# A change to a kernel

A Trainium2 kernel in Tile. Each change is traced through the code before it is run; then its result is given, and at the end why.

## The inputs

From the reference program:

~~~python
kernel_name = 'mk_conv_preact_d2_conv_nchw512_769f76'
~~~

The reference program's inputs, by name, type and shape:

~~~text
x: float32 [2, 512, 64, 64]
L0_conv_dw_w: float32 [512, 1, 3, 3]
L0_conv_dw_b: float32 [512]
L0_conv_ln_g: float32 [512]
L0_conv_ln_b: float32 [512]
L0_conv_off_w: float32 [512, 288]
L0_conv_off_b: float32 [288]
L0_conv_mask_w: float32 [512, 144]
L0_conv_mask_b: float32 [144]
L0_conv_in_w: float32 [512, 512]
L0_conv_in_b: float32 [512]
L0_conv_out_w: float32 [512, 512]
L0_conv_out_b: float32 [512]
L1_conv_Wq: float32 [64, 512]
L1_conv_Wk: float32 [64, 512]
L1_conv_Wv: float32 [512, 512]
L1_conv_align_w: float32 [64]
L1_conv_Wfc: float32 [512, 512]
L1_conv_bfc: float32 [512]
L1_conv_gamma: float32 [512]
L1_conv_beta: float32 [512]
~~~

## The kernel

This version passes the check below. Parts that the changes do not touch are left out, as marked.

~~~python
from collections import deque
from contextlib import ExitStack
import concourse.bass as bass
import concourse.tile as tile
from concourse import mybir
from concourse.masks import make_identity
from concourse._compat import with_exitstack
F32 = mybir.dt.float32
I32 = mybir.dt.int32
AF = mybir.ActivationFunctionType
ALU = mybir.AluOpType
AX = mybir.AxisListType
PSUM = bass.MemoryType.PSUM
DRAM = bass.MemoryType.DRAM
P = 128
NB = 2
C = 512
KB = C // P
H = W = 64
S = H * W
WP = W + 2
NPOS = WP * WP
XPL = 4420
G = 16
CG = C // G
NP = 9
GP = G * NP
CH = 512
NCH = S // CH
ROWS = CH // W
NT = S // P
NQ = NPOS // P
QLAST = NQ * P
CORNERS = (0, 1, WP, WP + 1)
DQ = 64
RND = 12582912.0
EPS = 1e-5
@with_exitstack
def general_path(ctx: ExitStack, tc: tile.TileContext, t_in: dict, out: bass.AP):
# ... lines 40 to 42 left out
    const = ctx.enter_context(tc.tile_pool(name="const", bufs=1))
    dram = ctx.enter_context(tc.tile_pool(name="dram", bufs=1, space=DRAM))
    tables = [dram.tile([NPOS * G, 4 * CG], F32, name=f"table{n}") for n in range(NB)]
    x1_d = [dram.tile([NCH, P, KB, CH], F32, name=f"x1_{n}") for n in range(NB)]
    c0_d = dram.tile([NCH, P, KB, CH], F32, name="c0")
    def load(name, shape, src=None, pool=const):
        t = pool.tile(shape, F32, name=f"{name}_sb")
        nc.sync.dma_start(t, t_in[name] if src is None else src)
        return t
    def load_w(name, cols, pool):
        return load(name, [P, KB, cols], t_in[name].rearrange("(kb p) m -> p kb m", p=P), pool)
    gmat = load("gmat", [P, P])
    ident = const.tile([P, P], F32, name="ident")
    make_identity(nc, ident)
    eps = const.tile([P, 1], F32, name="eps")
    nc.vector.memset(eps, EPS)
    stats2 = [const.tile([P, KB, NCH, 6], F32, name=f"stats2_{n}") for n in range(NB)]
    def group_norm(mv, k, small, psum):
        p1 = psum.tile([P, CH], F32, tag="st", name="gn_p1")
        nc.tensor.matmul(p1[:, : 2 * k], gmat, mv.rearrange("p k s -> p (k s)"), start=True, stop=True)
        gm = small.tile([P, k, 2], F32, name=f"gn_gm{k}")
        nc.vector.tensor_copy(gm.rearrange("p k s -> p (k s)"), p1[:, : 2 * k])
        d = small.tile([P, k], F32, name=f"gn_d{k}")
        nc.vector.tensor_sub(d, mv[:, :, 0], gm[:, :, 0])
        nc.vector.tensor_mul(d, d, d)
        p2 = psum.tile([P, CH], F32, tag="st", name="gn_p2")
        nc.tensor.matmul(p2[:, :k], gmat, d, start=True, stop=True)
        var = small.tile([P, k], F32, name=f"gn_var{k}")
        nc.vector.tensor_add(var, gm[:, :, 1], p2[:, :k])
        nc.scalar.activation(var, var, AF.Sqrt, bias=eps)
        sc = small.tile([P, k], F32, name=f"gn_sc{k}")
        nc.vector.reciprocal(sc, var)
        bi = small.tile([P, k], F32, name=f"gn_bi{k}")
        nc.vector.scalar_tensor_tensor(bi, gm[:, :, 0], -1.0, sc, ALU.mult, ALU.mult)
        return sc, bi
    with ExitStack() as l0:
        wp = l0.enter_context(tc.tile_pool(name="l0w", bufs=1))
        big = l0.enter_context(tc.tile_pool(name="l0big", bufs=4))
        cv = l0.enter_context(tc.tile_pool(name="l0conv", bufs=2))
        gp = l0.enter_context(tc.tile_pool(name="l0gather", bufs=4))
        sm = l0.enter_context(tc.tile_pool(name="l0small", bufs=2))
        ps = l0.enter_context(tc.tile_pool(name="l0ps", bufs=2, space=PSUM))
        xp = wp.tile([P, KB, XPL], F32, name="xp")
        for kb in range(KB):
# ... lines 87 to 104 left out
        ones = wp.tile([P, P], F32, name="ones_c")
        nc.vector.memset(ones, 1.0 / C)
        def build_table(n):
            for kb in range(KB):
                raw = []
                st = sm.tile([P, 8, 6], F32, name="gn_st")
                for h in range(2):
                    t = big.tile([P, S // 2], F32, tag="big", name="xraw")
# ... lines 113 to 116 left out
                mv = sm.tile([P, 1, 2], F32, name="gn_mv")
# ... lines 118 to 128 left out
            if QLAST < NPOS:
                z = sm.tile([(NPOS - QLAST) * G, 4 * CG], F32, name="zeros")
                nc.vector.memset(z, 0.0)
                nc.sync.dma_start(rows[QLAST * G :, :], z)
            for k in range(NQ):
                quad = big.tile([P, G, 4, CG], F32, tag="big", name="quad")
                for j, d in enumerate(CORNERS):
                    pq = ps.tile([P, C], F32, tag="mm", bufs=4, name="pq")
# ... lines 137 to 151 left out
        feats = {}
        def features(n, ch):
            a = cv.tile([P, KB, CH], F32, tag="conv", name="conv")
            for kb in range(KB):
                acc = a[:, kb, :].rearrange("p (r c) -> p r c", c=W)
                img = xp[:, kb, :NPOS].rearrange("p (r c) -> p r c", c=WP)
                for tap in range(9):
                    r0 = ch * ROWS + tap // 3
                    src = img[:, r0 : r0 + ROWS, tap % 3 : tap % 3 + W]
                    wt = dw_w[:, kb, tap : tap + 1]
                    if tap == 0:
                        nc.vector.tensor_scalar(acc, src, wt, dw_b[:, kb : kb + 1], ALU.mult, ALU.add)
                    else:
                        nc.vector.scalar_tensor_tensor(acc, src, wt, acc, ALU.mult, ALU.add)
                yield
            def mean_over_c(src):
                p = ps.tile([P, CH], F32, tag="st", name="p_mean")
                for kb in range(KB):
                    nc.tensor.matmul(p, ones, src[:, kb, :], start=(kb == 0), stop=(kb == KB - 1))
                return p
            mu = mean_over_c(a)
            nc.vector.tensor_sub(a, a, mu.unsqueeze(1).to_broadcast([P, KB, CH]))
            f = cv.tile([P, KB, CH], F32, tag="feat", name="feat")
            nc.scalar.activation(f, a, AF.Square)
            yield
            var = mean_over_c(f)
            rstd = sm.tile([P, CH], F32, name="rstd", bufs=1)
            nc.scalar.activation(rstd, var, AF.Sqrt, bias=eps)
            nc.vector.reciprocal(rstd, rstd)
            yield
            nc.vector.tensor_mul(a, a, rstd.unsqueeze(1).to_broadcast([P, KB, CH]))
            for kb in range(KB):
                nc.scalar.activation(
                    f[:, kb, :], a[:, kb, :], AF.Gelu,
                    bias=ln_b[:, kb : kb + 1], scale=ln_g[:, kb : kb + 1],
                )
            feats[n, ch] = f
            yield
        points = {}
        def sampling(n, t):
            f = feats[n, t // 4]
            cols = slice((t % 4) * P, (t % 4 + 1) * P)
            po = ps.tile([P, C], F32, tag="mm", bufs=4, name="po")
# ... lines 195 to 198 left out
            xy = sm.tile([P, 2 * GP], F32, name="xy")
# ... lines 200 to 203 left out
            m = sm.tile([P, G, NP], F32, name="m")
# ... lines 205 to 207 left out
            r = sm.tile([P, 2 * GP], F32, name="r")
# ... lines 209 to 211 left out
            pos = sm.tile([P, GP], F32, name="pos", bufs=1)
            nc.vector.scalar_tensor_tensor(pos, r[:, GP:], float(WP), r[:, :GP], ALU.mult, ALU.add)
            idx = sm.tile([P, GP], I32, name="idx")
            nc.vector.scalar_tensor_tensor(idx, pos, float(G), gidx, ALU.mult, ALU.add)
            yield
            sx = sm.tile([P, G], F32, name="sx")
# ... lines 218 to 224 left out
            wt = sm.tile([P, GP, 4], F32, name="wt")
            lo = sm.tile([P, GP], F32, name="lo", bufs=1)
            hi = sm.tile([P, GP], F32, name="hi", bufs=1)
# ... lines 228 to 236 left out
        def step(queue):
            while queue:
                try:
                    next(queue[0])
                    return
                except StopIteration:
                    queue.popleft()
        def drain(queue):
            while queue:
                step(queue)
# ... lines 247 to 250 left out
        for n in range(NB):
            for t in range(NT):
                ch, sub = divmod(t, 4)
                if sub == 0:
                    res = big.tile([P, KB, CH], F32, tag="big", name="res")
                    nc.sync.dma_start(res, x_v[n, :, :, ch * CH : (ch + 1) * CH])
                    dT = big.tile([P, KB, CH], F32, tag="big", name="dT")
# ... lines 258 to 265 left out
                acc = sm.tile([P, G, CG], F32, name="acc")
                for g in range(G):
                    v = gp.tile([P, NP, 4 * CG], F32, name="v")
# ... lines 269 to 282 left out
                pt = ps.tile([P, KB, P], F32, tag="tr", name="p_tr")
# ... lines 284 to 286 left out
                if sub == 3:
                    for cb in range(KB):
                        py = ps.tile([P, C], F32, tag="mm", bufs=4, name="py")
# ... lines 290 to 304 left out
    with ExitStack() as l1:
        xc = l1.enter_context(tc.tile_pool(name="xc", bufs=10))
        bnp = l1.enter_context(tc.tile_pool(name="bnp", bufs=1))
        gamma = load("L1_conv_gamma", [P, KB], None, bnp)
        beta = load("L1_conv_beta", [P, KB], None, bnp)
        bst = bnp.tile([P, KB, NB * NCH, 6], F32, name="bst")
        last = []
        with ExitStack() as at:
            aw = at.enter_context(tc.tile_pool(name="l1w", bufs=1))
            kv = at.enter_context(tc.tile_pool(name="l1kv", bufs=1))
            wk2 = at.enter_context(tc.tile_pool(name="l1work", bufs=2))
            ps = at.enter_context(tc.tile_pool(name="l1ps", bufs=2, space=PSUM))
# ... lines 317 to 321 left out
            ones = aw.tile([P, P], F32, name="ones_k")
            nc.vector.memset(ones, 1.0)
            nmz = aw.tile([P, 4, DQ + 1], F32, name="nmz")
            nc.vector.memset(nmz, 0.0)
            wv = xc.tile([P, KB, C], F32, tag="xc", name="wv")
            nc.sync.dma_start(wv, t_in["L1_conv_Wv"].rearrange("(kb p) m -> p kb m", p=P))
            wc = aw.tile([P, KB, C], F32, name="wc")
            for cb in range(KB):
                pw = ps.tile([P, C], F32, tag="mm", name="pw")
# ... lines 331 to 336 left out
            for n in range(NB):
                mv = wk2.tile([P, KB, 2], F32, name="mv2")
# ... lines 339 to 341 left out
                kT = kv.tile([DQ + 1, S], F32, name="kT")
                nc.vector.memset(kT[DQ : DQ + 1, :], 1.0)
                vt = kv.tile([P, S // P, C], F32, name="vt")
                xs = []
                for ch in range(NCH):
                    xt = xc.tile([P, KB, CH], F32, tag="xc", name="xt")
# ... lines 348 to 354 left out
                    pk = ps.tile([P, CH], F32, tag="mm", name="pk")
# ... lines 356 to 360 left out
                    for sub in range(4):
                        pv = ps.tile([P, C], F32, tag="av", bufs=4, name="pv")
# ... lines 363 to 368 left out
                def queries(qb):
                    pq = ps.tile([P, CH], F32, tag="mm", name="pq")
# ... lines 371 to 374 left out
                    q = wk2.tile([DQ + 1, CH], F32, name="q")
                    nc.scalar.activation(q[:DQ, :], pq[:DQ, :], AF.Tanh)
                    nc.vector.tensor_scalar(q[:DQ, :], q[:DQ, :], al, None, ALU.mult)
                    mx = wk2.tile([P, 4, NCH], F32, name="mx")
                    for qi in range(4):
                        for j in range(NCH):
                            pm = ps.tile([P, CH], F32, tag="mm", name="pm")
# ... lines 382 to 387 left out
                    pn = ps.tile([P, CH], F32, tag="mm", name="pn")
# ... lines 389 to 393 left out
                for qb in range(NCH):
                    qn = queries(qb + 1) if qb + 1 < NCH else None
                    av = [ps.tile([P, CH], F32, tag="av", bufs=4, name=f"av{cb}") for cb in range(KB)]
                    tot = wk2.tile([P, CH], F32, name="tot", bufs=1)
                    def probs(kt):
                        pS = ps.tile([P, CH], F32, tag="st", name="pS")
                        nc.tensor.matmul(pS, kT[:, kt * P : (kt + 1) * P], q, start=True, stop=True)
                        e = wk2.tile([P, CH], F32, name="e", bufs=3)
                        nc.scalar.activation(e, pS, AF.Exp)
                        if kt == 0:
                            nc.vector.tensor_copy(tot, e)
                        else:
                            nc.vector.tensor_add(tot, tot, e)
                        return e
# ... lines 408 to 416 left out
                    pr = ps.tile([P, CH], F32, tag="mm", name="pr")
                    nc.tensor.matmul(pr, ones, tot, start=True, stop=True)
                    rin = wk2.tile([P, CH], F32, name="rin", bufs=1)
                    nc.vector.reciprocal(rin, pr)
                    ct = xc.tile([P, KB, CH], F32, tag="xc", name="ct")
                    for cb in range(KB):
                        nc.vector.tensor_mul(ct[:, cb, :], av[cb], rin)
                        pf = ps.tile([P, CH], F32, tag="mm", name="pf")
# ... lines 425 to 438 left out
        fin = l1.enter_context(tc.tile_pool(name="fin", bufs=4))
        bmv = bnp.tile([P, KB, 2], F32, name="bmv")
        for kb in range(KB):
            nc.vector.bn_aggr(bmv[:, kb, :], bst[:, kb, :, :].rearrange("p a b -> p (a b)"))
        bsc = bnp.tile([P, KB], F32, name="bsc")
# ... lines 444 to 446 left out
        bsh = bnp.tile([P, KB], F32, name="bsh")
        nc.vector.tensor_mul(bsh, bmv[:, :, 0], bsc)
        nc.vector.tensor_sub(bsh, beta, bsh)
        for n in reversed(range(NB)):
            for ch in range(NCH):
                xr = fin.tile([P, KB, CH], F32, name="xr")
                nc.sync.dma_start(xr, x1_d[n][ch])
                if n + 1 < NB:
                    ct = fin.tile([P, KB, CH], F32, name="cr")
# ... lines 456 to 465 left out
WIN = W + 4
PR, PC = 4, 8
SY, SX = PR + 4, PC + 4
SN = SY * SX
PX = W // PC
SEL0 = (PR - 1) * SX + PC - 1
NW = 25
NSEQ = NB * NCH
SUM_MAX = 1e20
SCORE_MAX = 40.0
@with_exitstack
def kernel_body(ctx: ExitStack, tc: tile.TileContext, t_in: dict, out: bass.AP):
    nc = tc.nc
    keep = ctx.enter_context(tc.tile_pool(name="keep", bufs=1))
    far = keep.tile([P, NSEQ], F32, name="far")
    sums = keep.tile([P, 2, 4 * G], F32, name="sums")
    nc.vector.memset(sums, 1.0)
    window_path(tc, t_in, out, far, sums)
    with tc.tile_pool(name="flag", bufs=1) as fp, tc.tile_pool(name="flagps", bufs=1, space=PSUM) as fps:
        ident = fp.tile([P, P], F32, name="ident_f")
        make_identity(nc, ident)
        om1 = fp.tile([P, 1], F32, name="om1")
        nc.vector.tensor_reduce(om1, far, AX.X, ALU.max)
        nc.vector.tensor_scalar(om1, om1, 0.0, 2.0, ALU.is_gt, ALU.mult)
        sm1 = fp.tile([P, 1], F32, name="sm1")
# ... lines 491 to 496 left out
        pt = fps.tile([1, P], F32, name="pt_f")
        nc.tensor.transpose(pt, om1, ident)
        om2 = fp.tile([1, 1], F32, name="om2")
        nc.vector.tensor_reduce(om2, pt, AX.X, ALU.max)
        al = fp.tile([DQ, 2], F32, name="al_f")
# ... lines 502 to 504 left out
        pa = fps.tile([1, 1], F32, name="pa_f")
        nc.tensor.matmul(pa, al[:, 1:2], al[:, 0:1], start=True, stop=True)
        nc.vector.tensor_max(om2, om2, pa)
        beyond = keep.tile([1, 1], I32, name="beyond")
# ... lines 509 to 514 left out
def window_path(ctx: ExitStack, tc: tile.TileContext, t_in: dict, out: bass.AP, far: bass.AP, sums: bass.AP):
# ... lines 516 to 518 left out
    const = ctx.enter_context(tc.tile_pool(name="wconst", bufs=1))
    dram = ctx.enter_context(tc.tile_pool(name="wdram", bufs=1, space=DRAM))
    x1_d = [dram.tile([NCH, P, KB, CH], F32, name=f"wx1_{n}") for n in range(NB)]
    c0_d = dram.tile([NCH, P, KB, CH], F32, name="wc0")
    def load(name, shape, src=None, pool=const):
        t = pool.tile(shape, F32, name=f"{name}_sb")
        nc.sync.dma_start(t, t_in[name] if src is None else src)
        return t
    def load_w(name, cols, pool):
        return load(name, [P, KB, cols], t_in[name].rearrange("(kb p) m -> p kb m", p=P), pool)
    gmat = load("gmat", [P, P])
    ident = const.tile([P, P], F32, name="ident")
    make_identity(nc, ident)
    eps = const.tile([P, 1], F32, name="eps")
    nc.vector.memset(eps, EPS)
    stats2 = [const.tile([P, KB, NCH, 6], F32, name=f"stats2_{n}") for n in range(NB)]
    def group_norm_steps(mv, k, small, psum, result):
        p1 = psum.tile([P, CH], F32, tag="mm", name="gn_p1")
        nc.tensor.matmul(p1[:, : 2 * k], gmat, mv.rearrange("p k s -> p (k s)"), start=True, stop=True)
        yield
        gm = small.tile([P, k, 2], F32, name=f"gn_gm{k}")
        nc.vector.tensor_copy(gm.rearrange("p k s -> p (k s)"), p1[:, : 2 * k])
        d = small.tile([P, k], F32, name=f"gn_d{k}")
# ... lines 542 to 544 left out
        p2 = psum.tile([P, CH], F32, tag="mm", name="gn_p2")
        nc.tensor.matmul(p2[:, :k], gmat, d, start=True, stop=True)
        yield
        var = small.tile([P, k], F32, name=f"gn_var{k}")
# ... lines 549 to 551 left out
        sc = small.tile([P, k], F32, name=f"gn_sc{k}")
        nc.vector.reciprocal(sc, var)
        bi = small.tile([P, k], F32, name=f"gn_bi{k}")
        nc.vector.scalar_tensor_tensor(bi, gm[:, :, 0], -1.0, sc, ALU.mult, ALU.mult)
        result += [sc, bi]
    def group_norm(mv, k, small, psum):
        result = []
        for _ in group_norm_steps(mv, k, small, psum, result):
            pass
        return result
    with ExitStack() as l0:
        wp = l0.enter_context(tc.tile_pool(name="w0w", bufs=1))
        io = l0.enter_context(tc.tile_pool(name="w0io", bufs=1))
        cv = l0.enter_context(tc.tile_pool(name="w0conv", bufs=1))
        sm = l0.enter_context(tc.tile_pool(name="w0small", bufs=1))
        ps = l0.enter_context(tc.tile_pool(name="w0ps", bufs=4, space=PSUM))
        xt_d = [dram.tile([WIN, WIN, C], F32, name=f"xt_{n}") for n in range(NB)]
        aw_d = [dram.tile([4 * P, CH], F32, name=f"aw_{i}") for i in range(2)]
        xn = wp.tile([P, KB, ROWS + 2, W], F32, name="xn")
        bt = wp.tile([P, G, 2 * PX, PR * PC], F32, name="bt")
        awT = [wp.tile([P, G, CH // 2], F32, name=f"awT{h}") for h in range(2)]
        img = [t.rearrange("p g q -> p (g q)") for t in awT]
        img += [bt.rearrange("p g q d -> p (g q d)")[:, h * S : (h + 1) * S] for h in range(2)]
        for kb in range(KB):
            for h in range(2):
                eng = nc.sync if h else nc.scalar
                eng.dma_start(img[kb][:, h * (S // 2) : (h + 1) * (S // 2)], x_v[0, :, kb, h * (S // 2) : (h + 1) * (S // 2)])
        in_w = load_w("L0_conv_in_w", C, wp)
        in_b = load("L0_conv_in_b", [P, C], t_in["L0_conv_in_b"].partition_broadcast(P), wp)
# ... lines 581 to 584 left out
        om_w = wp.tile([P, KB, 3, NP, G], F32, name="om_w_pg")
        om_b = wp.tile([P, 3, NP, G], F32, name="om_b_pg")
        om_w0 = cv.tile([P, KB, 3 * GP], F32, tag="feat", name="om_w_sb")
        nc.sync.dma_start(om_w0, t_in["om_w"].rearrange("(kb p) m -> p kb m", p=P))
        om_b0 = cv.tile([P, 3 * GP], F32, tag="dT", name="om_b_sb")
        nc.sync.dma_start(om_b0, t_in["om_b"].partition_broadcast(P))
        for kb in range(KB):
            nc.gpsimd.tensor_copy(om_w[:, kb], om_w0[:, kb].rearrange("p (a g k) -> p a k g", a=3, k=NP))
        nc.gpsimd.tensor_copy(om_b, om_b0.rearrange("p (a g k) -> p a k g", a=3, k=NP))
        out_w = load_w("L0_conv_out_w", C, wp)
        out_b = load("L0_conv_out_b", [P, KB], None, wp)
        ones = wp.tile([P, P], F32, name="ones_c")
        nc.vector.memset(ones, 1.0 / C)
        id32 = wp.tile([P, 32], F32, name="id32")
# ... lines 599 to 601 left out
        sel = wp.tile([P, SEL0 + SN], F32, name="sel")
# ... lines 603 to 607 left out
        zero = cv.tile([P, C], F32, tag="conv", name="zero")
# ... lines 609 to 614 left out
        def image_stats(n):
            mv = sm.tile([P, KB, 2], F32, name="gn_mv")
            size = CH if n == 0 else CH // 2
            pieces, ahead = deque((kb, h) for kb in range(KB) for h in range(S // size)), deque()
            for kb in range(KB):
                st = sm.tile([P, 16, 6], F32, name="gn_st")
                for h in range(S // size):
                    if n == 0:
                        t = img[kb][:, h * size : (h + 1) * size]
                    else:
                        while len(ahead) < 2 and pieces:
                            k2, h2 = pieces.popleft()
                            ahead.append(io.tile([P, size], F32, name="xraw", bufs=2))
                            nc.sync.dma_start(ahead[-1], x_v[n, :, k2, h2 * size : (h2 + 1) * size])
                        t = ahead.popleft()
                    nc.vector.bn_stats(st[:, h, :], t)
                    yield
                nc.vector.bn_aggr(mv[:, kb, :], st[:, : S // size].rearrange("p a b -> p (a b)"))
            yield
            result = []
            yield from group_norm_steps(mv, KB, sm, ps, result)
            sc, bi = result
            gn[n] = [sm.tile([P, KB], F32, name=f"gn_{k}{n}") for k in ("scale", "bias")]
            nc.vector.tensor_copy(gn[n][0], sc)
            nc.vector.tensor_copy(gn[n][1], bi)
        def project(i):
            n, ch = divmod(i, NCH)
            sc, bi = gn[n]
            lo, hi = max(ch * ROWS - 1, 0), min(ch * ROWS + ROWS + 1, H)
            r0 = lo - (ch * ROWS - 1)
            raws = deque()
            def read(kb):
                if i == 0:
                    raws.append(img[kb][:, lo * W : hi * W].rearrange("p (r c) -> p r c", c=W))
                else:
                    t = io.tile([P, ROWS + 2, W], F32, name="raw", bufs=2)
                    nc.sync.dma_start(t[:, : hi - lo, :].rearrange("p r c -> p (r c)"), x_v[n, :, kb, lo * W : hi * W])
                    raws.append(t[:, : hi - lo, :])
            read(0)
            read(1)
            yield
            if ch == 0:
                nc.gpsimd.memset(xn[:, :, 0, :], 0.0)
            if ch == NCH - 1:
                nc.gpsimd.memset(xn[:, :, ROWS + 1, :], 0.0)
            for kb in range(KB):
                nc.scalar.activation(
                    xn[:, kb, r0 : r0 + hi - lo, :], raws.popleft(),
                    AF.Identity, bias=bi[:, kb : kb + 1], scale=sc[:, kb : kb + 1],
                )
                if kb + 2 < KB:
                    read(kb + 2)
                yield
            for t in range(ROWS // 2):
                pq = ps.tile([P, C], F32, tag="mm", name="pq")
                for kb in range(KB):
                    nc.tensor.matmul(
                        pq, xn[:, kb, 1 + 2 * t : 3 + 2 * t, :].rearrange("p r c -> p (r c)"), in_w[:, kb, :],
                        start=(kb == 0), stop=(kb == KB - 1),
                    )
                yield
                xj = io.tile([P, C], F32, name="xj", bufs=2)
                nc.vector.tensor_add(xj, pq, in_b)
                for r in range(2):
                    nc.sync.dma_start(xt_d[n][2 + ch * ROWS + 2 * t + r, 2 : W + 2, :], xj[r * W : (r + 1) * W, :])
                yield
        feats = {}
        def features(i):
            a = cv.tile([P, KB, CH], F32, tag="conv", name="conv")
            def tap_of(kb, tap):
                dy, dx = tap // 3, tap % 3 - 1
                acc = a[:, kb, :].rearrange("p (r c) -> p r c", c=W)
                src = xn[:, kb, dy : dy + ROWS, max(dx, 0) : W + min(dx, 0)]
                return acc[:, :, max(-dx, 0) : W + min(-dx, 0)], src, dw_w[:, kb, tap : tap + 1]
            for kb in range(KB):
                dst, src, wt = tap_of(kb, 1)
                nc.scalar.activation(dst, src, AF.Identity, bias=dw_b[:, kb : kb + 1], scale=wt)
            yield
            for kb in range(KB):
                for tap in (0, 2, 3, 4, 5, 6, 7, 8):
                    dst, src, wt = tap_of(kb, tap)
                    nc.vector.scalar_tensor_tensor(dst, src, wt, dst, ALU.mult, ALU.add)
                    if tap < 8:
                        yield
                if kb == 1:
                    tot = sm.tile([P, CH], F32, tag="tot", name="tot")
                    nc.gpsimd.tensor_add(tot, a[:, 0, :], a[:, 1, :])
                elif kb > 1:
                    nc.gpsimd.tensor_add(tot, tot, a[:, kb, :])
                yield
            def mean_over_c(tot):
                p = ps.tile([P, CH], F32, tag="mm", name="p_mean")
                nc.tensor.matmul(p, ones, tot, start=True, stop=True)
                return p
            mu = mean_over_c(tot)
            yield
            nc.vector.tensor_sub(a, a, mu.unsqueeze(1).to_broadcast([P, KB, CH]))
            f = cv.tile([P, KB, CH], F32, tag="feat", name="feat")
            for kb in range(KB):
                nc.scalar.activation(f[:, kb, :], a[:, kb, :], AF.Square)
                if kb == 1:
                    sq = sm.tile([P, CH], F32, tag="tot", name="sq")
                    nc.gpsimd.tensor_add(sq, f[:, 0, :], f[:, 1, :])
                elif kb > 1:
                    nc.gpsimd.tensor_add(sq, sq, f[:, kb, :])
            yield
            var = mean_over_c(sq)
            rstd = sm.tile([P, CH], F32, tag="tot", name="rstd")
            nc.scalar.activation(rstd, var, AF.Sqrt, bias=eps)
            yield
            nc.vector.reciprocal(rstd, rstd)
            nc.vector.tensor_mul(a, a, rstd.unsqueeze(1).to_broadcast([P, KB, CH]))
            yield
            for kb in range(KB):
                nc.scalar.activation(
                    f[:, kb, :].rearrange("p (c q) -> p c q", c=PC), a[:, kb, :].rearrange("p (q c) -> p c q", c=PC),
                    AF.Gelu, bias=ln_b[:, kb : kb + 1], scale=ln_g[:, kb : kb + 1],
                )
            feats[i] = f
            yield
        def weights(i):
            f = feats.pop(i)
            o = sm.tile([P, 3, NP, 4 * G], F32, tag="o", name="o")
            for t in range(4):
                po = ps.tile([P, CH], F32, tag="mm", name="po")
# ... lines 740 to 753 left out
            tx = sm.tile([P, 2, 3, NP, 4 * G], F32, tag="tx", name="tx")
# ... lines 755 to 763 left out
            sx = sm.tile([P, 4 * G], F32, name="sx")
# ... lines 765 to 767 left out
            nc.vector.reciprocal(sx, sx)
            nc.vector.tensor_mul(m, m, sx.unsqueeze(1).to_broadcast([P, NP, 4 * G]))
            yield
            nc.vector.tensor_mul(tx[:, 1], tx[:, 1], m.unsqueeze(1).to_broadcast([P, 3, NP, 4 * G]))
            aw = sm.tile([P, 5, 5, 4 * G], F32, name="aw")
            nc.gpsimd.memset(aw.rearrange("p y x q -> p (y x q)"), 0.0)
            yield
            myk = tx[:, 1].rearrange("p d k q -> p k d q")
            txk = tx[:, 0].rearrange("p d k q -> p k d q")
            for k in (4, 0, 1, 2, 3, 5, 6, 7, 8):
                kx, ky = divmod(k, 3)
                dst = aw[:, ky : ky + 3, kx : kx + 3, :]
                pk = dst if k == 4 else sm.tile([P, 3, 3, 4 * G], F32, tag="pk", name="pk")
# ... lines 781 to 784 left out
                if k != 4:
                    nc.vector.tensor_add(dst, dst, pk)
                yield
            at = sm.tile([P, 4, NW * G], F32, tag="o", name="at")
            nc.scalar.copy(
                at.rearrange("p t (w g) -> p t w g", g=G), aw.rearrange("p y x (t g) -> p t (y x) g", t=4)
            )
            yield
            r = sm.tile([P, 4, CH], F32, tag="tx", name="rows")
            for b in range(4):
                nr = min(P, NW * G - P * b)
                pt = ps.tile([P, 4, P], F32, tag="mm", name="p_tr")
                for t in range(4):
                    nc.tensor.transpose(pt[:nr, t, :], at[:, t, P * b : P * b + nr], ident)
                nc.scalar.copy(r[:nr, b, :], pt[:nr].rearrange("p t q -> p (t q)"))
                nc.sync.dma_start(aw_d[i % 2][P * b : P * b + nr, :], r[:nr, b, :])
                yield
            for half in range(2):
                for q0 in (64 * (i % 2), 64 * (i % 2) + 32):
                    nc.sync.dma_start(
                        awT[half][q0 : q0 + NW],
                        aw_d[i % 2][: NW * G, half * (CH // 2) : (half + 1) * (CH // 2)].rearrange("(w g) q -> w g q", g=G),
                    )
            yield
        patches = {}
        def fetch(i, s):
            if i >= NSEQ:
                return
            n, ch = divmod(i, NCH)
            t = io.tile([P, PX, C], F32, name="patch", bufs=2)
            for p in range(PX):
                nc.sync.dma_start(
                    t[:SN, p, :], xt_d[n][ch * ROWS + PR * s : ch * ROWS + PR * s + SY, PC * p : PC * p + SX, :]
                )
            patches[i, s] = t
        def sample(i):
            n, ch = divmod(i, NCH)
            q0 = 64 * (i % 2)
            at = [
                [t[q : q + NW].rearrange("w g (c s r p) -> w c r g s p", c=PC // 2, s=2, r=PR) for q in (q0, q0 + 32)]
                for t in awT
            ]
            for half, r in [(half, r) for half in range(2) for r in range(PR)]:
                pb = ps.tile([P, 4, 2 * PX * G], F32, tag="big", bufs=2, name="pb")
                for k in (0, 2, 1, 3):
                    off, h = SEL0 - (r * SX + half * 4 + k), k // 2
                    nc.tensor.matmul(
                        pb[:SN, k, :], sel[q0 + 32 * h : q0 + 32 * h + NW, off : off + SN], at[half][h][:, k, r],
                        start=True, stop=True,
                    )
                d0 = r * PC + half * 4
                dst = bt[:SN].rearrange("s g q d -> s d (g q)")[:, d0 : d0 + 4, :]
                nc.scalar.copy(dst, pb[:SN])
                yield
            res = {}
            def read(cb):
                res[cb] = io.tile([P, CH], F32, name="res", bufs=2)
                nc.sync.dma_start(res[cb], x_v[n, :, cb, ch * CH : (ch + 1) * CH])
            dT = cv.tile([P, KB, CH], F32, tag="dT", name="dT")
            for s in range(2):
                xp = patches.pop((i, s))
                for cb in range(KB):
                    pa = ps.tile([P, PX, 4, PR * PC], F32, tag="big", bufs=2, name="pa")
                    for p in range(PX):
                        nc.tensor.matmul(
                            pa[:, p], xp[:SN, p, cb * P : (cb + 1) * P],
                            bt[:SN, 4 * cb : 4 * cb + 4, PX * s + p, :], start=True, stop=True,
                        )
                    for q in range(4):
                        rows = slice(CG * q, CG * (q + 1))
                        dst = dT[rows, cb, s * (CH // 2) : (s + 1) * (CH // 2)].rearrange(
                            "p (r q c) -> p q r c", r=PR, c=PC)
                        src = pa[rows, :, q, :].rearrange("p q (r c) -> p q r c", c=PC)
                        nc.scalar.copy(dst, src)
                    if s and cb < 2:
                        read(cb)
                    if cb == KB - 1:
                        fetch(i + 1, s)
                    yield
            for cb in range(KB):
                py = ps.tile([P, CH], F32, tag="mm", name="py")
                for kb in range(KB):
                    nc.tensor.matmul(
                        py, out_w[:, kb, cb * P : (cb + 1) * P], dT[:, kb, :], start=(kb == 0), stop=(kb == KB - 1)
                    )
                yield
                t = res.pop(cb)
                nc.vector.scalar_tensor_tensor(t, py, out_b[:, cb : cb + 1], t, ALU.add, ALU.add)
                nc.vector.bn_stats(stats2[n][:, cb, ch, :], t)
                nc.sync.dma_start(x1_d[n][ch][:, cb, :], t)
                if cb + 2 < KB:
                    read(cb + 2)
                yield
        def run(*generators):
            for gen in generators:
                for _ in gen:
                    pass
        class Chain:
            def __init__(self, stage, i):
                self.steps = stage(i) if 0 <= i < NSEQ else iter(())
            def __call__(self, steps=1):
                for _ in range(steps):
                    next(self.steps, None)
            def rest(self):
                for _ in self.steps:
                    pass
        def period(y, v, m, w, f, g, p, more):
            p()
            f(3)
            y()
            y()
            v(4)
            more()
            v()
            for taps in (4, 4):
                y()
                f(taps)
                more()
                y()
            for k, taps in enumerate((5, 5, 5, 4)):
                more()
                w()
                f(taps)
                if k:
                    m(2)
                w()
                more()
            m(2)
            f(2)
            f()
            w()
            y()
            f()
            y()
            w()
            m()
            p()
            w()
            m()
            p()
            w(2)
            m()
            p()
            w()
            m()
            p()
            f()
            w()
            m()
            f()
            more()
            for k, steps in enumerate((2, 2, 2, 1)):
                p()
                w(steps)
                if k == 0:
                    f()
                p()
                more()
                if k < 3:
                    m()
            g()
            w()
# ... lines 947 to 962 left out
    with ExitStack() as l1:
        xc = l1.enter_context(tc.tile_pool(name="w1xc", bufs=10))
        bnp = l1.enter_context(tc.tile_pool(name="w1bnp", bufs=1))
        gamma = load("L1_conv_gamma", [P, KB], None, bnp)
        beta = load("L1_conv_beta", [P, KB], None, bnp)
        bst = bnp.tile([P, KB, NB * NCH, 6], F32, name="bst")
        last = []
        with ExitStack() as at:
            aw = at.enter_context(tc.tile_pool(name="w1w", bufs=1))
            kv = at.enter_context(tc.tile_pool(name="w1kv", bufs=1))
            wk2 = at.enter_context(tc.tile_pool(name="w1work", bufs=2))
            ps = at.enter_context(tc.tile_pool(name="w1ps", bufs=2, space=PSUM))
            wq = aw.tile([P, KB, 2, DQ], F32, name="wq2")
            wk = aw.tile([P, KB, 2, DQ], F32, name="wk2")
            al = aw.tile([P, 1], F32, name="al2")
# ... lines 978 to 983 left out
            ones = aw.tile([P, P], F32, name="ones_k")
            nc.vector.memset(ones, 1.0)
            wv = xc.tile([P, KB, C], F32, tag="xc", name="wv")
            nc.sync.dma_start(wv, t_in["L1_conv_Wv"].rearrange("(kb p) m -> p kb m", p=P))
            wc = aw.tile([P, KB, C], F32, name="wc")
            for cb in range(KB):
                pw = ps.tile([P, C], F32, tag="mm", name="pw")
# ... lines 991 to 996 left out
            NPAIR = S // P // 2
            for n in range(NB):
                mv = wk2.tile([P, KB, 2], F32, name="mv2")
# ... lines 1000 to 1002 left out
                kT = kv.tile([P, S], F32, name="kT")
                vt = kv.tile([P, S // P, C], F32, name="vt")
                xs = []
                for ch in range(NCH):
                    xt = xc.tile([P, KB, CH], F32, tag="xc", name="xt")
# ... lines 1008 to 1014 left out
                    pk = ps.tile([P, CH], F32, tag="mm", name="pk")
# ... lines 1016 to 1021 left out
                    for sub in range(4):
                        pv = ps.tile([P, C], F32, tag="av", bufs=4, name="pv")
# ... lines 1024 to 1029 left out
                def queries(qb):
                    pq = ps.tile([P, CH], F32, tag="mm", name="pq")
                    for kb in range(KB):
                        nc.tensor.matmul(
                            pq, wq[:, kb].rearrange("p h d -> p (h d)"), xs[qb][:, kb, :],
                            start=(kb == 0), stop=(kb == KB - 1),
                        )
                    q = wk2.tile([P, CH], F32, name="q")
                    nc.scalar.activation(q, pq, AF.Tanh)
                    nc.vector.tensor_scalar(q, q, al, None, ALU.mult)
                    return q
                tots = {}
                def probs(qb, kp, q):
                    pS = ps.tile([P, 2, CH], F32, tag="st", bufs=1, name="pS")
# ... lines 1044 to 1046 left out
                    e = wk2.tile([P, 2, CH], F32, name="e", bufs=3)
                    nc.scalar.activation(e, pS, AF.Exp)
                    if kp == 0:
                        tots[qb] = wk2.tile([P, CH], F32, name="tot", bufs=2)
# ... lines 1051 to 1057 left out
                for qb in range(NCH):
                    av = [ps.tile([P, CH], F32, tag="av", bufs=4, name=f"av{cb}") for cb in range(KB)]
# ... lines 1060 to 1076 left out
                    pr = ps.tile([P, CH], F32, tag="mm", name="pr")
                    nc.tensor.matmul(pr, ones, tot, start=True, stop=True)
                    rin = wk2.tile([P, CH], F32, name="rin", bufs=1)
                    nc.vector.reciprocal(rin, pr)
                    ct = xc.tile([P, KB, CH], F32, tag="xc", name="ct")
                    for cb in range(KB):
                        nc.vector.tensor_mul(ct[:, cb, :], av[cb], rin)
                    for cb in range(KB):
                        pf = ps.tile([P, CH], F32, tag="mm", name="pf")
# ... lines 1086 to 1099 left out
        fin = l1.enter_context(tc.tile_pool(name="w1fin", bufs=4))
        bmv = bnp.tile([P, KB, 2], F32, name="bmv")
        for kb in range(KB):
            nc.vector.bn_aggr(bmv[:, kb, :], bst[:, kb, :, :].rearrange("p a b -> p (a b)"))
        bsc = bnp.tile([P, KB], F32, name="bsc")
# ... lines 1105 to 1107 left out
        bsh = bnp.tile([P, KB], F32, name="bsh")
        nc.vector.tensor_mul(bsh, bmv[:, :, 0], bsc)
        nc.vector.tensor_sub(bsh, beta, bsh)
        for n in reversed(range(NB)):
            for ch in range(NCH):
                xr = fin.tile([P, KB, CH], F32, name="xr")
                nc.sync.dma_start(xr, x1_d[n][ch])
                if n + 1 < NB:
                    ct = fin.tile([P, KB, CH], F32, name="cr")
# ... lines 1117 to 1140 left out
    pix, pt = np.arange(P)[:, None], np.arange(GP)[None, :]
# ... lines 1142 to 1144 left out
    row, col = pos // WP, pos % WP
# ... lines 1146 to 1150 left out
def kernel(**inputs):
# ... lines 1152 to 1155 left out
    for name, a in _arrays(inputs).items():
        arrays[f"in_{name}"] = a
        aps[name] = nc.dram_tensor(f"in_{name}", a.shape, mybir.dt.from_np(a.dtype), kind="ExternalInput").ap()
    out = nc.dram_tensor("out_0", (NB, C, H, W), F32, kind="ExternalOutput").ap()
# ... lines 1160 to 1164 left out
~~~

## The check

Each version is built for the chip and then run in the instruction-level simulator with its race detector on. The run must end, and the outputs must be finite and agree with the reference within bounds. A version can fail by a data race, a semaphore race, a deadlock, NaN or inf, wrong values, a read of memory that it has not written, or a refusal by the build. The simulator fills memory that was never written with NaN and refuses most reads of bytes that still belong to an earlier tile. Tile gives a tile its slot at its first write; tiles of one tag take their slots in the order in which the code first writes them, while other ready work may be reordered; a deadlock over slots is found when the kernel is built.

## Change 1, to the kernel above

~~~diff
--- before.py
+++ after.py
@@ -566,12 +566,13 @@
         sm = l0.enter_context(tc.tile_pool(name="w0small", bufs=1))
         ps = l0.enter_context(tc.tile_pool(name="w0ps", bufs=4, space=PSUM))
         xt_d = [dram.tile([WIN, WIN, C], F32, name=f"xt_{n}") for n in range(NB)]
-        aw_d = [dram.tile([4 * P, CH], F32, name=f"aw_{i}") for i in range(2)]
         xn = wp.tile([P, KB, ROWS + 2, W], F32, name="xn")
         bt = wp.tile([P, G, 2 * PX, PR * PC], F32, name="bt")
-        awT = [wp.tile([P, G, CH // 2], F32, name=f"awT{h}") for h in range(2)]
-        img = [t.rearrange("p g q -> p (g q)") for t in awT]
-        img += [bt.rearrange("p g q d -> p (g q d)")[:, h * S : (h + 1) * S] for h in range(2)]
+        awT = wp.tile([P, G, P], F32, name="awT")
+        img = [bt.rearrange("p g q d -> p (g q d)")[:, h * S : (h + 1) * S] for h in range(2)]
+        img += [
+            io.tile([P, PX, C], F32, tag="patch", name=f"img{h}", bufs=2).rearrange("p q c -> p (q c)") for h in range(2)
+        ]
         for kb in range(KB):
             for h in range(2):
                 eng = nc.sync if h else nc.scalar
@@ -586,7 +587,7 @@
         om_b = wp.tile([P, 3, NP, G], F32, name="om_b_pg")
         om_w0 = cv.tile([P, KB, 3 * GP], F32, tag="feat", name="om_w_sb")
         nc.sync.dma_start(om_w0, t_in["om_w"].rearrange("(kb p) m -> p kb m", p=P))
-        om_b0 = cv.tile([P, 3 * GP], F32, tag="dT", name="om_b_sb")
+        om_b0 = cv.tile([P, 3 * GP], F32, tag="dT", name="om_b_sb", bufs=2)
         nc.sync.dma_start(om_b0, t_in["om_b"].partition_broadcast(P))
         for kb in range(KB):
             nc.gpsimd.tensor_copy(om_w[:, kb], om_w0[:, kb].rearrange("p (a g k) -> p a k g", a=3, k=NP))
@@ -647,11 +648,11 @@
                 if i == 0:
                     raws.append(img[kb][:, lo * W : hi * W].rearrange("p (r c) -> p r c", c=W))
                 else:
-                    t = io.tile([P, ROWS + 2, W], F32, name="raw", bufs=2)
+                    t = io.tile([P, ROWS + 2, W], F32, name="raw", bufs=3)
                     nc.sync.dma_start(t[:, : hi - lo, :].rearrange("p r c -> p (r c)"), x_v[n, :, kb, lo * W : hi * W])
                     raws.append(t[:, : hi - lo, :])
-            read(0)
-            read(1)
+            for kb in range(3):
+                read(kb)
             yield
             if ch == 0:
                 nc.gpsimd.memset(xn[:, :, 0, :], 0.0)
@@ -662,8 +663,8 @@
                     xn[:, kb, r0 : r0 + hi - lo, :], raws.popleft(),
                     AF.Identity, bias=bi[:, kb : kb + 1], scale=sc[:, kb : kb + 1],
                 )
-                if kb + 2 < KB:
-                    read(kb + 2)
+                if kb + 3 < KB:
+                    read(kb + 3)
                 yield
             for t in range(ROWS // 2):
                 pq = ps.tile([P, C], F32, tag="mm", name="pq")
@@ -730,11 +731,14 @@
                     f[:, kb, :].rearrange("p (c q) -> p c q", c=PC), a[:, kb, :].rearrange("p (q c) -> p c q", c=PC),
                     AF.Gelu, bias=ln_b[:, kb : kb + 1], scale=ln_g[:, kb : kb + 1],
                 )
-            feats[i] = f
-            yield
+                if kb % 2:
+                    feats[i] = f
+                    yield
         def weights(i):
             f = feats.pop(i)
-            o = sm.tile([P, 3, NP, 4 * G], F32, tag="o", name="o")
+            o = sm.tile([P, 3, NP, 4 * G], F32, name="o")
+            aw = sm.tile([P, 5, 5, 4 * G], F32, name="aw")
+            nc.gpsimd.memset(aw.rearrange("p y x q -> p (y x q)"), 0.0)
             for t in range(4):
                 po = ps.tile([P, CH], F32, tag="mm", name="po")
                 for kb in range(KB):
@@ -768,11 +772,10 @@
             nc.vector.reciprocal(sx, sx)
             nc.vector.tensor_mul(m, m, sx.unsqueeze(1).to_broadcast([P, NP, 4 * G]))
             yield
-            nc.vector.tensor_mul(tx[:, 1], tx[:, 1], m.unsqueeze(1).to_broadcast([P, 3, NP, 4 * G]))
-            aw = sm.tile([P, 5, 5, 4 * G], F32, name="aw")
-            nc.gpsimd.memset(aw.rearrange("p y x q -> p (y x q)"), 0.0)
-            yield
-            myk = tx[:, 1].rearrange("p d k q -> p k d q")
+            my = sm.tile([P, 3, NP, 4 * G], F32, name="my")
+            nc.vector.tensor_mul(my, tx[:, 1], m.unsqueeze(1).to_broadcast([P, 3, NP, 4 * G]))
+            yield
+            myk = my.rearrange("p d k q -> p k d q")
             txk = tx[:, 0].rearrange("p d k q -> p k d q")
             for k in (4, 0, 1, 2, 3, 5, 6, 7, 8):
                 kx, ky = divmod(k, 3)
@@ -785,27 +788,17 @@
                 if k != 4:
                     nc.vector.tensor_add(dst, dst, pk)
                 yield
-            at = sm.tile([P, 4, NW * G], F32, tag="o", name="at")
+            at = sm.tile([P, G, 4, 32], F32, tag="tx", name="at")
             nc.scalar.copy(
-                at.rearrange("p t (w g) -> p t w g", g=G), aw.rearrange("p y x (t g) -> p t (y x) g", t=4)
+                at.rearrange("p g t w -> p w t g")[:, :NW], aw.rearrange("p y x (t g) -> p (y x) t g", t=4)
             )
             yield
-            r = sm.tile([P, 4, CH], F32, tag="tx", name="rows")
             for b in range(4):
-                nr = min(P, NW * G - P * b)
                 pt = ps.tile([P, 4, P], F32, tag="mm", name="p_tr")
-                for t in range(4):
-                    nc.tensor.transpose(pt[:nr, t, :], at[:, t, P * b : P * b + nr], ident)
-                nc.scalar.copy(r[:nr, b, :], pt[:nr].rearrange("p t q -> p (t q)"))
-                nc.sync.dma_start(aw_d[i % 2][P * b : P * b + nr, :], r[:nr, b, :])
-                yield
-            for half in range(2):
-                for q0 in (64 * (i % 2), 64 * (i % 2) + 32):
-                    nc.sync.dma_start(
-                        awT[half][q0 : q0 + NW],
-                        aw_d[i % 2][: NW * G, half * (CH // 2) : (half + 1) * (CH // 2)].rearrange("(w g) q -> w g q", g=G),
-                    )
-            yield
+                for g in range(4):
+                    nc.tensor.transpose(pt[:, g, :], at[:, 4 * b + g].rearrange("p t w -> p (t w)"), ident)
+                nc.scalar.copy(awT[:, 4 * b : 4 * b + 4, :], pt)
+                yield
         patches = {}
         def fetch(i, s):
             if i >= NSEQ:
@@ -819,28 +812,21 @@
             patches[i, s] = t
         def sample(i):
             n, ch = divmod(i, NCH)
-            q0 = 64 * (i % 2)
-            at = [
-                [t[q : q + NW].rearrange("w g (c s r p) -> w c r g s p", c=PC // 2, s=2, r=PR) for q in (q0, q0 + 32)]
-                for t in awT
-            ]
-            for half, r in [(half, r) for half in range(2) for r in range(PR)]:
+            at = [awT[32 * t : 32 * t + NW].rearrange("w g (c s r p) -> w c r g s p", c=2, s=2, r=PR) for t in range(4)]
+            for c, r in [(c, r) for c in range(2) for r in range(PR)]:
                 pb = ps.tile([P, 4, 2 * PX * G], F32, tag="big", bufs=2, name="pb")
-                for k in (0, 2, 1, 3):
-                    off, h = SEL0 - (r * SX + half * 4 + k), k // 2
+                for t in (0, 2, 1, 3):
+                    off = SEL0 - (r * SX + 2 * t + c)
                     nc.tensor.matmul(
-                        pb[:SN, k, :], sel[q0 + 32 * h : q0 + 32 * h + NW, off : off + SN], at[half][h][:, k, r],
-                        start=True, stop=True,
+                        pb[:SN, t, :], sel[32 * t : 32 * t + NW, off : off + SN], at[t][:, c, r], start=True, stop=True
                     )
-                d0 = r * PC + half * 4
-                dst = bt[:SN].rearrange("s g q d -> s d (g q)")[:, d0 : d0 + 4, :]
-                nc.scalar.copy(dst, pb[:SN])
+                nc.scalar.copy(bt[:SN].rearrange("s g q (r t c) -> s r c t (g q)", r=PR, c=2)[:, r, c], pb[:SN])
                 yield
             res = {}
             def read(cb):
-                res[cb] = io.tile([P, CH], F32, name="res", bufs=2)
+                res[cb] = io.tile([P, CH], F32, name="res", bufs=4)
                 nc.sync.dma_start(res[cb], x_v[n, :, cb, ch * CH : (ch + 1) * CH])
-            dT = cv.tile([P, KB, CH], F32, tag="dT", name="dT")
+            dT = cv.tile([P, KB, CH], F32, tag="dT", name="dT", bufs=2)
             for s in range(2):
                 xp = patches.pop((i, s))
                 for cb in range(KB):
@@ -856,7 +842,7 @@
                             "p (r q c) -> p q r c", r=PR, c=PC)
                         src = pa[rows, :, q, :].rearrange("p q (r c) -> p q r c", c=PC)
                         nc.scalar.copy(dst, src)
-                    if s and cb < 2:
+                    if s:
                         read(cb)
                     if cb == KB - 1:
                         fetch(i + 1, s)
@@ -872,8 +858,6 @@
                 nc.vector.scalar_tensor_tensor(t, py, out_b[:, cb : cb + 1], t, ALU.add, ALU.add)
                 nc.vector.bn_stats(stats2[n][:, cb, ch, :], t)
                 nc.sync.dma_start(x1_d[n][ch][:, cb, :], t)
-                if cb + 2 < KB:
-                    read(cb + 2)
                 yield
         def run(*generators):
             for gen in generators:
@@ -890,51 +874,46 @@
                     pass
         def period(y, v, m, w, f, g, p, more):
             p()
+            y()
+            v(4)
             f(3)
             y()
-            y()
-            v(4)
-            more()
-            v()
-            for taps in (4, 4):
-                y()
-                f(taps)
-                more()
-                y()
-            for k, taps in enumerate((5, 5, 5, 4)):
-                more()
-                w()
-                f(taps)
-                if k:
-                    m(2)
+            for taps in (6, 7, 7, 6):
+                m(2)
                 w()
                 more()
-            m(2)
-            f(2)
+                f(taps)
+                w()
+                more()
+            f(3)
+            w()
+            m()
+            w()
+            m()
             f()
-            w()
             y()
             f()
             y()
-            w()
             m()
             p()
-            w()
-            m()
-            p()
+            y()
             w(2)
-            m()
-            p()
-            w()
+            y()
             m()
             p()
             f()
             w()
+            y()
+            w()
+            p()
             m()
             f()
+            y()
+            p()
             more()
-            for k, steps in enumerate((2, 2, 2, 1)):
+            for k, steps in enumerate((1, 2, 2, 3)):
                 p()
+                more()
                 w(steps)
                 if k == 0:
                     f()
@@ -942,7 +921,10 @@
                 more()
                 if k < 3:
                     m()
-            g()
+                if k == 0:
+                    f()
+                if k == 2:
+                    g()
             w()
         run(image_stats(0), project(0), features(0), project(1))
         v = Chain(weights, 0)
~~~

### Trace

1. Hunks in order.
- H1: `aw_d` removed; `awT` becomes one tile [P, 16, 128]; `img[0..1]` view `bt`; `img[2..3]` are two new tiles of tag "patch", bufs=2.
- H2: `om_b0` (tag "dT") gets bufs=2.
- H3, H4: `raw` bufs 2→3, reads run three ahead.
- H5: `features` yields after Gelu kb 1 and kb 3; `aw` and its memset move to the top of `weights`.
- H6: new tile `my` replaces the in-place `tx[:, 1]` product.
- H7: `at` becomes [P, 16, 4, 32] in tag "tx"; `r` and the DRAM round trip removed; 16 transposes into `pt` (tag "mm"), copied to `awT`.
- H8: `sample` reads `awT[32t:32t+25]`; `pb` matmuls use row tile 32t; `res` bufs 4; `dT` bufs 2.
- H9, H10: all four `res` reads are issued in s=1.
- H11, H12: `period` reordered.

2. SBUF, bytes per partition; is there room?
- `awT`: 2×16×256×4 = 32768 → 16×128×4 = 8192, −24576.
- `img[2..3]`: 8×512×4 = 16384 each, equal to `patch`, so 0.
- `raw`: 10×64×4 = 2560, +2560.
- `res`: +2×2048 = +4096.
- Tag "dT": 8192 per slot, +8192.
- `my`: 3×9×64×4 = 6912, +6912.
- `o` stays 6912 (the old `at` was 6400). Tag "tx" stays 2×6912 = 13824; the new `at` is 8192.
- Net: −24576 + 21760 = −2816. The footprint shrinks, and PSUM tags are unchanged.

3. H1: do the `img` tiles block the "patch" tag? Both are first written by the opening DMAs for kb 2 and 3, [P, 4096] each, fully covered by two halves of 2048. They are read by `image_stats(0)` and by `project(0)` with `i == 0`, both inside the first `run(...)`. Neither reader depends on a patch, so the slots are released before `fetch` needs them. The default tag of `name="patch"` is "patch" with bufs=2, which matches. No slot cycle arises here.

4. H2–H4: `om_b0` and `dT` now both state bufs=2. In `project`, `read(0..2)` fill three slots; the activation for kb=0 pops the first, then `read(3)` takes a slot freed by that activation. For kb=1, `1+3 < 4` is false. There are four reads and four pops.

5. H5: `feats[i] = f` is set at kb=1, before Gelu kb 2 and 3 are traced. If `weights` popped it then, it would read squares in `f[:, 2:]`. One `f()` step was added to `features` (33+1+1+1+1 steps, then 2 Gelu steps = 39). `period` counts 3+26+3+1+1+1+1+1+1 = 38, with 33 for the taps (1 + 4×8). Recount: the steps are 1, 32, mu, square, sqrt, mul, Gelu, Gelu = 39 yields; 38 calls leave one to other lines. The driver, lines 947–962, is left out, so this is not decided here.

6. H5, H6: `aw` is memset at the top of `weights` and accumulated later under the same name; Tile orders the GpSimd write before the vector writes. `my` is written whole by `tensor_mul(my, tx[:, 1], ...)` before `myk` is used. `at` in tag "tx" (bufs=1) is written from `aw` after the k loop, which holds the last visible reads of `tx` through `txk`. The slot frees, and `at` takes it with no cycle.

7. H7: who writes the bytes of `at` that the transposes read?
- The only write is `nc.scalar.copy(at.rearrange("p g t w -> p w t g")[:, :NW], ...)`. With NW = 25 it covers w = 0..24 for each (g, t); shapes [P, 25, 4, 16] agree on both sides.
- The read is `nc.tensor.transpose(pt[:, g, :], at[:, 4 * b + g].rearrange("p t w -> p (t w)"), ident)`, all 4×32 = 128 columns.
- b=0, g=0: elements 0..127 of each partition. Written are 0–24, 32–56, 64–88, 96–120. Unwritten are 25–31, 57–63, 89–95, 121–127.
- Middle trip b=2, g=1 (group 9): elements 1152..1279, with the same seven-column gaps. The last, group 15: 1920..2047, likewise.
- No memset of `at` appears; the diff prints every line from its allocation to the transposes.
- What do the gaps hold? `at` reuses the single "tx" slot, bytes 0..8191 of 13824. `tx` occupied that slot just before, and its readers `tx[:, 0]` and `tx[:, 1]` cover all 3456 elements, so the passing code had written them. Element 25 still belongs to `tx`.
- The old code had no gap: `at` was [P, 4, 400], written whole, and `nr` cut the last block to 16 columns.
- The simulator refuses most reads of bytes that still belong to an earlier tile. The first transpose of `weights(0)` makes such a read on every schedule. The gap rows of `awT` (25–31 and so on) are never used by `sample`, but the refusal applies to the read itself.

8. H7, remaining: `pt` [P, 4, 128] fp32 is one bank with four full-array transposes that accumulate nothing; the Trainium skill, page "PSUM — Partial Sum Buffer", describes four transposes packed in one bank as fine. The copy to `awT[:, 4b:4b+4, :]` matches in shape.

9. H8: PSUM banks of `pb`. One slice is 2×8×16 = 256 fp32 = 1 KiB, so t=0,1 lie in bank 0 and t=2,3 in bank 1. The row tiles are now 0, 32, 64, 96. Order (0, 2, 1, 3) puts row tiles 0 and 32 into bank 0 with one matmul between them; before, each bank had a single row tile (`h = k // 2`). The same page warns that TensorE writes from different row tiles into one bank and quadrant collide. The Trainium skill, page "TensorE: Matmul & The Clock Gate", gives matmuls in-order start and end, yet lets row tiles run concurrently. This is a possible bank conflict. It lies in `sample(0)`, which needs `awT`, so at run time it follows step 7.

10. H8 operands: `sel[96:121]` is read for t=3; the old code read q0+32 = 96 for odd i, so those partitions hold data. Offsets: r=0, t=0, c=0 gives 43; r=3, t=3, c=1 gives 43 − 43 = 0; off+96 ≤ 139 = SEL0+SN. The `bt` index r×8+2t+c matches `(r t c)`. The column order of `f` per t is in `weights` lines left out.

11. `awT` lost its `i % 2` halves. A `weights(i+1)` write traced before the eight `pb` steps of `sample(i)` would give wrong values; the deciding driver lines are left out. `res` has four reads on four slots, each popped once in the `py` loop.

12. Weighing. The read of columns 25–31 of `at`, still holding `tx`, is certain on every schedule and comes in `weights(0)`, ahead of any `sample`. The row-tile conflict of step 9 ranks second and would come first only if the build itself rejected it. The ordering questions of steps 5 and 11 would show only as values at the end. The forecast is a refused read of another tile's bytes at the first transpose of `at`.

Verdict before the run: it reads memory that it has not written, or goes out of bounds (chance of passing: 5 in 100).

### Result

The version failed with a data race.

~~~text
PsumBankConflict: PSUM bank conflict (core 0): PE WRITE(pb_614) and the earlier PE WRITE(pb_614) both use PSUM bank 4, partitions 0-31, and nothing orders them: the earlier instruction is PE instruction #87 and engine PE is only synchronized with PE instructions through #86. PSUM collision: two Tensor Engine matmuls from different row tiles (stationary operands at SBUF partitions 0 and 32, tiling mode 32x128) write the same PSUM bank quadrant (partitions 0-95 and 0-95) without ordering. The PE array runs different row tiles of one tiling mode concurrently; on trn2 this is NRT error 1004 (PSUM_COLLISION) at 4 or more fp32 columns per matmul and silently wrong sums at 1-2 columns.
Prior Instruction I-615 :  PE Matmult wait:S[Activation_49]>=50 out=[dt.float32@pb_614_set:[[1024, 96], [1, 256]]] in=[dt.float32@awT_99_set:[[2048, 25], [128, 16], [32, 2], [1, 8]], dt.float32@sel_143_set+43:[[139, 25], [1, 96]]] start_tensor_calc=True stop_tensor_calc=True tile_size=(32, 128) tile_position=(0, 0) 
Current Instruction I-617 :  PE Matmult out=[dt.float32@pb_614_set+256:[[1024, 96], [1, 256]]] in=[dt.float32@awT_99_set+65536:[[2048, 25], [128, 16], [32, 2], [1, 8]], dt.float32@sel_143_set+4489:[[139, 25], [1, 96]]] start_tensor_calc=True stop_tensor_calc=True tile_size=(32, 128) tile_position=(32, 0) 
~~~

## Trying a fix

Step 9 found it: in `pb_614`, I-615 (row tile 0) and I-617 (row tile 32) write the two 256-column halves of bank 4. Each bank must serve one row tile, with two `c` values per `t`. Step 7's unwritten columns `NW:` of `at` are filled too, since the transposes read them.

~~~diff
--- before.py
+++ after.py
@@ -790,4 +790,5 @@
                 yield
             at = sm.tile([P, G, 4, 32], F32, tag="tx", name="at")
+            nc.gpsimd.memset(at[:, :, :, NW:], 0.0)
             nc.scalar.copy(
                 at.rearrange("p g t w -> p w t g")[:, :NW], aw.rearrange("p y x (t g) -> p (y x) t g", t=4)
@@ -814,12 +815,15 @@
             n, ch = divmod(i, NCH)
             at = [awT[32 * t : 32 * t + NW].rearrange("w g (c s r p) -> w c r g s p", c=2, s=2, r=PR) for t in range(4)]
-            for c, r in [(c, r) for c in range(2) for r in range(PR)]:
+            for half, r in [(half, r) for half in range(2) for r in range(PR)]:
                 pb = ps.tile([P, 4, 2 * PX * G], F32, tag="big", bufs=2, name="pb")
-                for t in (0, 2, 1, 3):
+                for k in (0, 2, 1, 3):
+                    t, c = 2 * half + k // 2, k % 2
                     off = SEL0 - (r * SX + 2 * t + c)
                     nc.tensor.matmul(
-                        pb[:SN, t, :], sel[32 * t : 32 * t + NW, off : off + SN], at[t][:, c, r], start=True, stop=True
+                        pb[:SN, k, :], sel[32 * t : 32 * t + NW, off : off + SN], at[t][:, c, r], start=True, stop=True
                     )
-                nc.scalar.copy(bt[:SN].rearrange("s g q (r t c) -> s r c t (g q)", r=PR, c=2)[:, r, c], pb[:SN])
+                d0 = r * PC + half * 4
+                dst = bt[:SN].rearrange("s g q d -> s d (g q)")[:, d0 : d0 + 4, :]
+                nc.scalar.copy(dst, pb[:SN])
                 yield
             res = {}
~~~

Slices k=0,1 share a bank and row tile 2*half; k=2,3 share the other bank and row tile 2*half+1. Column 2t+c equals 4*half+k, so the four slices land in `bt` at `d0` to `d0+3`, still in eight steps. The memset writes seven columns per group and `t`, disjoint from the copy, and adds no space. The remaining risk is a hidden fault in the reordered `period`, whose driver lines are left out. Chance of passing: 85 in 100.

The patched version passed the check.

The run confirms that the regrouped slices remove the collision, and the build, the race detector and the values pass with it (the patched version was not run on a chip). This cures the fault, and keeps the one-tile `awT`, the eight `pb` steps and the `period` order. "Each bank must serve one row tile" is too strong: it holds for row tiles of one tiling mode in one bank quadrant, where no wait or explicit drain orders the two writes. The need for the memset of `at` is unproven.

## Why change 1 failed

The Trainium skill, page "PSUM — Partial Sum Buffer", gives the deciding rule: different row tiles must not write one bank quadrant at once, and software has to order them. Queue order does not order row tiles of one tiling mode, even with a matmul of that mode between the two writes. The kernel before the change had the same order (0, 2, 1, 3), but `h = k // 2` gave each bank one row tile. At 256 columns a chip would report error 1004, by that page and the message.

The trace in hindsight. Step 9 named the conflict but called it "a possible bank conflict", although its bank arithmetic and the rule it cited made it certain on the first trip of `sample(0)`.

Step 7 went wrong: "The first transpose of `weights(0)` makes such a read on every schedule." Its count of the gaps is right, and so is its finding that the copy alone writes `at` before the transposes. The refusal was assumed. The failing version reached the `pb` matmuls, which read `awT` and so come after those transposes, and no refusal was reported. Why the simulator accepts that read is not shown, and the memset in the patched version does not settle it.

Step 12 then ranked this assumed refusal above the fault backed by printed lines. It also held that the conflict "would come first only if the build itself rejected it"; it was reported first, as a data race.

The patched version keeps `period` and passes, so the ordering doubts of steps 5 and 11 caused no failure in the check.

To carry over. When a change alters which start partition of the stationary operand feeds which slice of a PSUM tile, map each slice to its bank and quadrants, and check that no bank quadrant is written by two row tiles of one tiling mode without a wait or an explicit drain between their writes. Two row tiles of one tiling mode in one bank quadrant with only queue order between them are a collision, even with another matmul of that mode issued in between.
